# A change to a kernel

A Trainium2 kernel in raw Bass. Each change is traced through the code before it is run; then its result is given, and at the end why.

## The inputs

The reference program's inputs, by name, type and shape:

~~~text
L0_attn_x: float32 [8, 512, 128]
L0_attn_Wg: float32 [128, 128]
L0_attn_bg: float32 [128]
L0_attn_Wi: float32 [128, 128]
L0_attn_bi: float32 [128]
L0_attn_A: float32 [128]
L0_attn_Bp: float32 [128]
L0_attn_Cp: float32 [128]
L0_attn_Dp: float32 [128]
L0_attn_gamma: float32 [128]
L0_attn_beta: float32 [128]
L0_attn_Wfg: float32 [128, 128]
L0_attn_bfg: float32 [128]
L0_attn_Wfu: float32 [128, 128]
L0_attn_bfu: float32 [128]
L0_attn_Wfd: float32 [128, 128]
L0_attn_bfd: float32 [128]
L0_attn_Wo: float32 [128, 128]
L0_attn_bo: float32 [128]
L0_ffn_Wg: float32 [128, 12]
L0_ffn_Wup: float32 [12, 128, 512]
L0_ffn_bup: float32 [12, 512]
L0_ffn_Wdown: float32 [12, 512, 128]
L0_ffn_bdown: float32 [12, 128]
~~~

## The kernel

This version passes the check below. Parts that the changes do not touch are left out, as marked.

~~~python
from contextlib import ExitStack
import concourse.bass as bass
from concourse import mybir
F32 = mybir.dt.float32
BF16 = mybir.dt.bfloat16
F16 = mybir.dt.float16
U32 = mybir.dt.uint32
I32 = mybir.dt.int32
ALU = mybir.AluOpType
ACT = mybir.ActivationFunctionType
AX = mybir.AxisListType
P = 128
D = 128
HID = 512
C = HID // P
E = 12
EX = E + 1
K = 3
T = 4096
NTT = T // P
NS = NTT // 4
NPH = 4
SEQS = ((0, 1, 2, 3), (4, 5, 6, 7), (0, 1, 2), (3, 4, 5, 6, 7))
AT = tuple(4 * s[0] for s in SEQS)
NT = tuple(4 * len(s) for s in SEQS)
FULL = K * NT[0] + E
NTL = (FULL, K * NTT + E - 1 - FULL) + tuple((K * n * P + E * (P - 1)) // P for n in NT[2:])
NG = tuple((n + 3) // 4 for n in NTL)
TILE0 = tuple(sum(NTL[:n]) for n in range(NPH))
GROUP0 = tuple(sum(NG[:n]) for n in range(NPH))
MT, ML = max(NT), max(NTL)
HS = 3
FRONT = (HS, 3, 2, 3)
GA = tuple(-((E * (P - 1) - (K * (AT[1] * (n == 1) + 4 * f) - FULL * (n == 1)) * P) // P) // 4 for n, f in enumerate(FRONT))
NA = tuple(4 * g for g in GA)
GM = -((E * (P - 1) - K * NT[0] * P) // P) // 4
NM = 4 * GM
NF, NB = 4 * HS, NT[0] - 4 * HS
CAP = MT * P + P
ROWS = E * CAP + P
DXW = D + 4
DX = (D, D, D, DXW)
YROWS = (NTL[0] * P, (NTL[0] - NM + NTL[1]) * P, NTL[2] * P)
OUTSIDE = 1.0e5
NW = 3
NXL = 3
NYS = 4
NROW = 7
NR = 4
ZERO = NTT * P // 2
BEYOND = 16384.0
RSQRT_SEED = float(0x5F3759DF)
R2, R1, R0 = 0.375145406, -3.335914569, 5.001549558
COUNTS = "worked out on the chip from counts of at most a list's tokens"
TILES = [(n, k) for n in range(NPH) for k in range(NTL[n])]
GROUPS = [(n, g) for n in range(NPH) for g in range(NG[n])]
NI = len(TILES)
NSC = 8
def size(n, g):
    return min(4, NTL[n] - 4 * g)
def rank(s, p):
    return NS * p + s + 1
def listed(s, p):
    n = next(n for n in (2 * p, 2 * p + 1) if s in SEQS[n])
    return n, s - SEQS[n][0]
FIRST = [("P", "WC", 0), ("PA", "TF", 0), ("PA", "TF", 1), ("P", "L", 0), ("PA", "TF", 2), ("P", "L", 1), ("P", "L", 2),
         ("PA", "B", 0), ("A", "N", 0), ("A", "N", 1), ("A", "N", 2), ("PA", "TF", 3), ("P", "KA", 0),
         ("A", "KA", 0), ("A", "RS", 0), ("A", "GL", 0), ("P", "IA", 0), ("P", "L", 3)]
SECOND = [("P", "KB", 0, 1), ("V", "R3", 0, 1), ("A", "N", 3, 2), ("V", "R4", 0, 2), ("V", "R5", 0, 2), ("V", "R6", 0, 3),
          ("V", "R7", 0, 3), ("V", "R7", 1, 3), ("V", "R7", 2, 3), ("V", "R7", 3, 3), ("V", "R8", 3, 4), ("P", "IB", 0, 6), ("V", "R9", 0, 7), ("V", "R10", 0, 7),
          ("V", "R11", 0, 12)]
THIRD = [("V", "ST", 4, 4), ("V", "ST", 5, 5), ("V", "ST", 6, 6), ("V", "ST", 7, 7), ("V", "RT", 0, 8),
         ("PA", "T", 4, 5), ("PA", "T", 5, 6), ("PA", "T", 6, 7), ("PA", "T", 7, 8),
         ("PV", "L", 4, 6), ("PV", "L", 5, 7), ("PV", "L", 6, 8), ("PV", "L", 7, 9),
         ("A", "N", 4, 9), ("A", "N", 5, 10), ("A", "N", 6, 11), ("A", "N", 7, 12),
         ("V", "Q2", 0, 9), ("P", "KC", 0, 10), ("V", "Q3", 0, 11), ("V", "Q4", 0, 12), ("V", "Q5", 0, 13), ("V", "Q6", 0, 14),
         ("V", "Q7", 0, 15)]
THIRD += [("V", "Q8", s, 16 + s // 2) for s in range(NS)]
THIRD += [("V", "R8", s, 15 + s) for s in SEQS[1]]
THIRD += [("P", "IC", 0, 23), ("V", "Q10", 0, 24), ("V", "Q11", 0, 25), ("V", "Q12", 1, 28), ("V", "A1", 1, 29), ("V", "A2", 1, 29),
          ("V", "Q13", 1, 30), ("A", "Z", 1, 30), ("V", "Z1", 1, 31), ("V", "Z2", 1, 32), ("V", "Z3", 1, 33), ("V", "Y3", 1, 35)]
BIAS = [("V", "B3", 36), ("PA", "W0", 36), ("PAV", "W1", 38), ("S", "W1", 40)]
AHEAD = 4 * NXL
def scattered_by(g):
    if g < NM - 1:
        return max(0, 2 * (g - NM + 9))
    return 18 + max(0, (g - NM - 2) // 2)
SCATTERED = tuple(scattered_by(k + AHEAD) for k in range(NTL[0] - AHEAD))
CHAIN = [
# ... lines 90 to 113 left out
POOL = (("Y", 0), ("Y", 1), ("Y", 2), ("Y", 3), ("K", 0), ("K", 1), ("K", 2), ("Y", 4), ("Y", 5), ("Y", 6), ("Y", 7),
        ("K", 3), ("K", 4), ("K", 5), ("K", 6), ("K", 7))
TABLES_A = [("V", "A0", 0), ("V", "A1", 1), ("V", "A2", 2)]
TABLES_B = [("V", "Z0", 0), ("A", "Z", 1), ("V", "Z1", 1), ("V", "Z2", 2), ("V", "Z2'", 3), ("V", "Z3", 3), ("V", "Y0", 4), ("V", "Y1", 5),
            ("V", "Y2", 6), ("V", "Y3", 7)]
TABLES_AT = {2: (TILE0[1] + 38, TILE0[1] + 44), 3: (TILE0[1] + 87, TILE0[1] + 99)}
FETCHED = tuple(min(K * NT[2], 12 + k // 2) if k > 1 else 0 for k in range(NTL[3]))
LEFT = (K * (NT[3] - 4) * P + E * (P - 1)) // P
FINAL_AT = tuple(next(k + 8 for k in range(NTL[3]) if FETCHED[k] >= K * (t + 1)) for t in range(NT[2]))
def schedule():
    slots = {x: {i: [] for i in range(-1, NI)} for x in "PAVS"}
    def put(engines, i, kind, s, p):
        for x in engines:
            slots[x][i].append((kind, s, p))
    for engines, kind, s in FIRST:
        put(engines, -1, kind, s, 0)
    for engines, kind, s, at in SECOND + THIRD:
        put(engines, at, kind, s, 0)
    for engines, kind, at in BIAS:
        put(engines, at, kind, 0, 0)
    for s in range(NS):
        for engines, kind, at in CHAIN:
# ... lines 136 to 139 left out
        for engines, kind, at in TABLES_A:
            put(engines, a + at, kind, n, 0)
        for engines, kind, at in TABLES_B:
            put(engines, b + at, kind, n, 0)
        for x in range(E // 2):
            put("S", b + 2 + x, "P", n, x)
    for t in range(NT[2]):
        put("V", TILE0[3] + FINAL_AT[t], f"F{t % 4}", t // 4, 1)
    return slots
SLOTS = schedule()
RING = {"WC": 1, "B": 1, "T": 1, "L": 1, "K": 1, "KA": 1, "KB": 1, "IA": 1, "IB": 1, "KC": 1, "IC": 1, "A1": 1, "A2": 2, "A3": 1, "A4": 1,
        "A5": 2, "A7": 1, "W0": 1, "W1": 1}
DRAIN = {("KB", 0): "VR4", ("IB", 0): "VR9", ("KC", 0): "VQ3", ("IC", 0): "VQ10", ("T", 0): "AT", ("L", 0): "VL", ("K", 0): "VK", ("A1", 0): "AA1",
         ("A2", 0): "AA2", ("A2", 1): "VC1", ("A3", 0): "AA3", ("A4", 0): "AA4", ("A5", 0): "AA5", ("A5", 1): "VU5",
         ("A7", 0): "VA7"}
PLACE = {(x,) + step: i for x in "AV" for i in range(NI) for step in SLOTS[x][i]}
def emptied(now, step, u):
    by = DRAIN.get((step[0], u))
    return max(now, PLACE[(by[0], by[1:]) + step[1:]]) if by and now >= 0 else now
def downs(i):
    return [i - 2, i - 1, i] if i == NI - 1 else [i - 2] if i >= 2 else []
def next_group(i):
    n, k = TILES[i]
    if n == 0 and k < 8:
        return 2 if k == 7 else None
    if k == (2 if n else 3):
        return GROUP0[n] + 1
    if k and k % 4 == 0 and k // 4 + 1 < NG[n]:
        return GROUP0[n] + k // 4 + 1
    return None
def tables_next(i):
    n, k = TILES[i]
    if n == 0 and k in (2, 6):
        return k // 4 + 1
    if k == NTL[n] - 2 and n + 1 < NPH:
        return GROUP0[n + 1]
    return next_group(i) if n or k > 7 else None
def weights_next(i):
    n, k = TILES[i]
    if k == NTL[n] - 3 and n + 1 < NPH:
        return GROUP0[n + 1]
    if k in (1, 5) and (n == 0 or k == 1):
        return GROUP0[n] + k // 4 + 1
    return next_group(i) if k % 4 == 0 and (n or k > 7) else None
def singles(n):
    return 4 if n else 8
def single(n, j):
    return (4 * n + 4 if n else 0) + j
def firsts(i):
    n, k = TILES[i]
    if n == 0 and k < 3:
        return [(0, j) for j in ([0], [1], [2, 3])[k]], []
    if k == NTL[n] - 1 and n + 1 < NPH:
        return [], [(n + 1, 0)]
    return [], [(n, k + 1)] if (n or k >= 3) and k < singles(n) - 1 else []
def ring():
    used, last = {}, {}
    free, now, n = [0] * 4, -1, 0
    def take(step, count):
        nonlocal n
        for u in range(count):
            b = min(range(4), key=lambda x: (free[x], (x - n) % 4))
            used.setdefault(step, []).append((4 + b, last.get(b)))
            last[b] = (step, u)
            free[b] = emptied(now, step, u) + 1
            n = b + 1
    for i in range(-1, NI):
        now = i
        if i >= 0:
            for n0, j in firsts(i)[0] + firsts(i)[1]:
# ... lines 210 to 212 left out
        for step in SLOTS["P"][i]:
            take(step, RING.get(step[0], 0))
    return used, last
USED, LAST = ring()
AIR = 6
# ... lines 218 to 230 left out
    for kind, s in POOL:
# ... lines 232 to 241 left out
NTH = pool_dmas()
BY_PE = ((3, 0, 4), (5, 0, 4), (7, 0, 2))
class Tick:
    def __init__(self, sem):
        self.sem, self.n = sem, 0
    def on(self, i):
        i.then_inc(self.sem, 1)
        self.n += 1
        return self.n
def macaron_kernel(nc, a, out):
    with ExitStack() as ctx:
        def sb(name, shape, dt=F32):
            return ctx.enter_context(nc.sbuf_tensor(name, shape, dt))
        def sem(name):
            return ctx.enter_context(nc.semaphore(name))
        psum = [ctx.enter_context(nc.psum_tensor(f"ps{i}", [P, 512], F32)) for i in range(8)]
        HB, YB = psum[0:2], psum[2:4]
        xs = [None] + [nc.dram_tensor(f"xs{n}", [ROWS, DX[n]], F32, kind="Internal").ap() for n in range(1, NPH)]
        xna = nc.dram_tensor("xna", [1 + ZERO, D], F32, kind="Internal").ap()
        xnb = nc.dram_tensor("xnb", [1 + ZERO, D], F32, kind="Internal").ap()
        xnc = nc.dram_tensor("xnc", [1 + T, D], F32, kind="Internal").ap()
        ys = [nc.dram_tensor(f"ys{n}", [YROWS[n], D], F32, kind="Internal").ap() for n in range(NPH - 1)]
        yk = nc.dram_tensor("yk", [K * NT[3] * P, D], F32, kind="Internal").ap()
        WU, WD = sb("WU", [P, C, E * D]), sb("WD", [P, E, HID])
        WT = [sb(f"WT{i}", [P, C, D]) for i in range(NW)]
        BU = sb("BU", [P, E * C])
        BD = sb("BD", [P, E * D])
        X = sb("X", [P, NTT, D])
        XN = sb("XN", [P, NTT, DXW])
# ... lines 271 to 277 left out
        LT = sb("LT", [P, P], BF16)
# ... lines 279 to 289 left out
        V, IX, WHO = sb("V", [P, NTT, 8]), sb("IX", [P, NTT, 8], U32), sb("WHO", [P, NTT, K])
# ... lines 291 to 297 left out
        MK, SL = sb("MK", [P, NTT, E]), sb("SL", [P, NTT, E])
# ... lines 299 to 307 left out
        PI, PM = sb("PI", [P, NTT, K], I32), sb("PM", [P, NTT, K], I32)
        PF, TF = sb("PF", [P, NTT, K]), sb("TF", [P, NTT, K])
        SG = sb("SG", [P, NTL[0]], U32)
# ... lines 311 to 319 left out
        OH = OHf[:, 0:NR * K * 4 * E].rearrange("p (q k t e) -> p q k t e", k=K, t=4, e=E)
        M = [sb(f"M{c}", [P, E, 4], BF16) for c in range(NR)]
# ... lines 322 to 325 left out
        SY = [sb(f"SY{n}", [P, len(SEQS[n]), K, 4], U32) for n in range(NPH - 1)]
# ... lines 327 to 330 left out
        WK = sb("WK", [P, NTT, K])
        SX = [None] + [sb(f"SX{n}", [P, K, NT[n]], U32) for n in range(1, NPH)]
        RC = [None, None] + [sb(f"RC{n}", [P, 2, E]) for n in range(2, NPH)]
# ... lines 334 to 341 left out
        EF = [None] + [sb(f"EF{n}", [P, NTL[n]]) for n in range(1, NPH)]
# ... lines 343 to 350 left out
        YG = sb("YG", [P, 16, K, D])
        WY = WD[:, :, :].rearrange("p e n -> p (e n)").rearrange("p (t k d) -> p t k d", k=K, d=D)
        YL = [YG[:, 12:16]] + [YG[:, 4 * q:4 * q + 4] for q in range(3)] + [WY[:, 0:4]]
        PO = YG[:, :, :, :].rearrange("p t k d -> p (t k d)").bitcast(F16).rearrange("p (t k r) -> p t k r", k=K, r=P)
        TE = [b[:, :].bitcast(F16)[:, 0:4 * K * NA[0]].rearrange("p (t k i) -> p t k i", k=K, i=NA[0])
# ... lines 356 to 386 left out
        def drained(use):
            (kind, s, p), u = use
            r, c = rank(s, p), s + 1
            if kind == "X":
                n, g = GROUPS[s]
                return (s_xh0, single(n, 4 * g + p) + 1) if 4 * g < singles(n) else (s_xh, s - n - 1)
            return {"T": (s_te, r), "L": (s_m, r), "K": (s_sx, s + 2), "KA": (s_ck, 2), "KB": (s_sl0, 2),
                    "IA": (s_sg, 1), "IB": (s_sg, 2), "KC": (s_sl0, 3), "IC": (s_sg, 3), "A1": (s_e1, c), "A2": ((s_a2, c), (s_c1, 2 * c - 1))[u % 2],
                    "A3": (s_n3, c), "A4": (s_e4, c), "A5": ((s_a5, s_u5)[u % 2], c), "A7": (s_X, c), "W0": (s_wt, 1),
                    "W1": (s_wb, 2), "B": (s_bu, 1), "WC": (s_wc, 2)}[kind]
        def landing(j):
            return s_air[j % AIR], 16 * (j // AIR + 1)
        def landings(js):
            return [landing(max(j for j in js if j % AIR == r)) for r in sorted({j % AIR for j in js})]
        def through(j):
            return landings(range(max(0, j - AIR + 1), j + 1))
        def landed(m):
            n, g = GROUPS[m]
            if n == 0:
                return landings([NTH["x", k] for k in range(4 * g, 4 * g + size(n, g))])
            return [(s_xl[m % NXL], 16 * sum(size(*GROUPS[x]) for x in range(NG[0], m + 1)
                                             if x % NXL == m % NXL and GROUPS[x][1]))]
        def first_landed(n, x):
            return (s_x1[x], 16 * n) if n else landing(NTH["x", x])
        def turned(n, x):
            m, j = GROUP0[n] + x // 4, x % 4
            return (s_xp0, single(n, x) // 4 * 3 + j + 1) if j < 3 else (s_xp, m + 1)
        def tables_of(n, g):
            return (s_tab0, 1 + (g >= GA[0]) + (g >= GM)) if n == 0 else (s_taba, n) if g < GA[n] else (s_tab, n)
        def scattered(n, count):
            return through(NTH["s", n, 4 * K * count - 1])
        def gathered(n, ts):
            return landings([NTH["y", n, K * t + k] for t in ts for k in range(K)])
        def homes(n, g):
            return [(0, g)] + [(1, g - GM)] * (g >= GM) if n == 0 else [(1, NG[0] - GM + g)] if n == 1 else [(n, g)]
        def stored(m):
            n, g = GROUPS[m]
            if n < 3:
                return [(s_ys[m % NYS], 16 * sum(len(homes(*GROUPS[x])) * (2 if GROUPS[x][1] == NG[GROUPS[x][0]] - 1 else 1)
                                                 for x in range(m % NYS, m + 1, NYS)))]
            return landings([NTH["k", k] for k in range(4 * g, 4 * g + size(n, g))])
        def table(e, t, n, g, top):
            return nc.values_load_multi_w_load_instructions(
                t[n][0:1, 4 * g:4 * g + size(n, g)], engines=(e.engine,), min_val=0, max_val=top,
                skip_runtime_bounds_check_because=COUNTS)[1]
        block = ctx.enter_context(nc.Block())
        @block.sync
        def _(e):
            pad_at = {}
            def load_x(q):
                e.dma_start(X[:, 4 * q:4 * q + 4, :], xv[:, 4 * q:4 * q + 4, :]).then_inc(s_x[q], 16)
            def load_down(a0, b0):
                for x in range(a0, b0):
                    e.dma_start(WD[:, x, :].rearrange("p (c d) -> p c d", d=D),
                                a["ffn_Wdown"][x].rearrange("(c p) d -> p c d", p=P)).then_inc(s_wdn, 16)
# ... lines 442 to 460 left out
            def spread_rows(to, s, b, signal):
                at = 4 * P * s + (1 if s >= 4 else 0)
                e.dma_start(to[at:at + 4 * P * (b - s), :].rearrange("(t p) d -> p t d", p=P),
                            XN[:, 4 * s:4 * b, 0:D]).then_inc(signal, 16)
# ... lines 465 to 467 left out
            def load_rows(m):
# ... lines 469 to 478 left out
                e.wait_ge(s_xp, m - NXL + 1)
                if n == 3 and g >= NXL:
                    e.wait_ge(s_row, g - NXL + 1)
                for j in range(size(n, g)):
                    e.dma_start(xl[m % NXL][:, j, 0:DX[n]], xs[n][bass.ds(at[j], P), :]
                                ).then_inc(s_xl[m % NXL] if g else s_x1[j], 16)
            def pads(n, x):
                if x % 2 == 0:
                    e.wait_ge(s_ep, n)
                    _, at = nc.values_load_multi_w_load_instructions(
                        eP[n][0:1, 2 * x:2 * x + 4], engines=(e.engine,), min_val=0, max_val=E * CAP - P,
                        skip_runtime_bounds_check_because=COUNTS)
                    for j in range(4):
                        pad_at[j] = at[j]
                for j in (0, 1):
                    e.dma_start(xs[n][bass.ds(pad_at[2 * (x % 2) + j], P), :], pad[:, 0:DX[n]]).then_inc(s_pad[n], 16)
            def bias3():
                for n in range(3):
                    e.wait_ge(s_bp, 2 * n + 1)
                    e.dma_start(BO3[n:n + 1, :], bob[n][:]).then_inc(s_b3, 16)
            def store_y(m):
                n, g = GROUPS[m]
                e.wait_ge(s_Y, TILE0[n] + 4 * g + size(n, g))
                for to, at in homes(n, g):
                    e.dma_start(ys[to].rearrange("(j p) d -> p j d", p=P)[:, 4 * at:4 * at + size(n, g), :],
                                Ys[m % NYS][:, 0:size(n, g), :]).then_inc(s_ys[m % NYS], 16)
            def store(g, a=0, b=4):
                e.dma_start(ov[:, 4 * g + a:4 * g + b, :], X[:, 4 * g + a:4 * g + b, :]).then_inc(s_out, 16)
# ... lines 507 to 513 left out
            for i, (n, k) in enumerate(TILES):
# ... lines 515 to 526 left out
                for q in range(2):
                    if n == 3 and k == FINAL_AT[4 * q + 3] + 4:
                        e.wait_ge(s_fin, q + 1)
                        store(q)
                m = GROUP0[n] + k // 4
                if n and k % 4 == 0 and k // 4 + 2 < NG[n]:
                    load_rows(m + 2)
                if n < 3 and k % 4 == 2 and k >= 4:
                    store_y(m - 1)
                if n + 1 < NPH and k in (NTL[n] - 4, NTL[n] - 3):
                    load_rows(GROUP0[n + 1] + k - (NTL[n] - 4))
            def load_y(q):
                src = yk.rearrange("(p t k) d -> p t k d", t=NT[3], k=K)
                e.dma_start(YL[q], src[:, 4 * q:4 * q + 4, :, :]).then_inc(s_fy[q], 16)
# ... lines 541 to 566 left out
        def _(e):
# ... lines 568 to 603 left out
            def scatter_x(s, p, x):
                n, q = listed(s, p)
                t, k = 4 * q + x // K, x % K
                if x == 0:
                    e.wait_ge(s_xn, rank(s, p))
                    e.wait_ge(s_sx, s + 2 if p else 1)
                j = NTH["s", n, 4 * K * q + x]
                e.wait_ge(*landing(j - AIR))
                e.indirect_dma_start(
                    xs[n], bass.IndirectOffsetOnAxis(SX[n][:, k, t:t + 1], 0), XN[:, AT[n] + t, 0:DX[n]], None).then_inc(s_air[j % AIR], 16)
            def gather_y(n, t, k):
                s = SEQS[n][t // 4]
                if t == 0 and k == 0:
                    e.wait_ge(s_sy, n + 1)
                    for m in range(GROUP0[n + 1] - NYS, GROUP0[n + 1]):
                        for w in stored(m):
                            e.wait_ge(*w)
                before = 2 if n == 2 else s // 4
                if before and t % 4 == 0 and k == 0:
                    e.wait_ge(s_cb[s % 4], before)
                j = NTH["y", n, K * t + k]
# ... lines 625 to 628 left out
            def scatter_y(k):
                n, g = 3, k // 4
                e.wait_ge(s_Y, TILE0[n] + k + 1)
                e.wait_ge(s_row, g + 1)
                j = NTH["k", k]
                e.wait_ge(*landing(j - AIR))
                e.indirect_dma_start(
                    yk, bass.IndirectOffsetOnAxis(row[g % NROW][:, k % 4:k % 4 + 1], 0),
                    Ys[(GROUP0[n] + g) % NYS][:, k % 4, :], None,
                    bounds_check=k_top, oob_is_err=False).then_inc(s_air[j % AIR], 16)
# ... lines 639 to 667 left out
        def _(e):
            wd_at = {}
            def bank(step, u=0):
                b, before = USED[step][u]
                if before:
                    e.wait_ge(*drained(before))
                return psum[b]
            def turn4(ps, src):
                for j in range(4):
                    i = e.transpose(ps[:, j * P:(j + 1) * P], src[j], ident[:])
                return i
            def side(step):
# ... lines 680 to 682 left out
                if kind == "T":
                    e.wait_ge(*((s_X, c) if p else (s_x[s], 16)))
                    turn4(bank(step), [X[:, 4 * s + j, :] for j in range(4)]).then_inc(s_tp, 1)
                elif kind == "TF":
                    e.wait_ge(s_x[s], 16)
                    turn4(psum[s], [X[:, 4 * s + j, :] for j in range(4)]).then_inc(s_tp, 1)
# ... lines 689 to 695 left out
                elif kind == "L":
# ... lines 697 to 701 left out
                    i.then_inc(s_lg, 1)
                elif kind in ("KA", "KB", "KC"):
                    m, mc, t, at = {"KA": (MF1, MG1, NF, 1), "KB": (MF2, MG2, NB, 2), "KC": (MF3, MG3, NT[1], 3)}[kind]
                    e.wait_ge(s_m0, at)
                    ct = bank(step)
                    e.matmul(ct[:, 0:t * E].rearrange("p (t e) -> p t e", e=E), LT[:], m[:, :, :].rearrange("p e t -> p t e"),
                             start=True, stop=True)
                    e.matmul(ct[:, E:t * E].rearrange("p (t e) -> p t e", e=E), ones[:],
                             mc[:, :, 0:t - 1].rearrange("p e t -> p t e"), start=False, stop=True, skip_group_check=True)
                    if kind == "KC":
                        e.matmul(ct[:, (t + 1) * E:(t + 2) * E], ones[:], mc[:, :, 4 * FRONT[1] - 1], start=True, stop=True,
                                 skip_group_check=True)
                    e.matmul(ct[:, t * E:(t + 1) * E], ones[:], mc[:, :, t - 1], start=True, stop=True,
                             skip_group_check=True).then_inc(s_ct0, 1)
                elif kind in ("IA", "IB", "IC"):
                    inv = bank(step)
                    a, b, tiles, before = {"IA": (0, NA[0], NF, 0), "IB": (NA[0], NM, NT[0], HS),
                                           "IC": (NM, NTL[0], NTT, HS + 4)}[kind]
                    for t in range(tiles):
                        e.wait_ge(s_ot, before + t // 4 + 1)
                        e.wait_ge(*((s_os, t + 1) if t < NSC else (s_oh, t - NSC + 1)))
                        for k in range(K):
                            i = e.matmul(inv[:, 0:b - a], PO[:, t, k, :], TE[t // 4][:, t % 4, k, 0:b - a],
                                         start=(t == 0 and k == 0), stop=(t == tiles - 1 and k == K - 1))
                    i.then_inc(s_inv, 1)
                elif kind == "K":
                    e.wait_ge(s_m, r)
                    ct = bank(step)
                    e.matmul(ct[:, 0:4 * E].rearrange("p (t e) -> p t e", e=E), LT[:],
                             M[q][:, :, :].rearrange("p e t -> p t e"), start=True, stop=True)
                    e.matmul(ct[:, E:4 * E].rearrange("p (t e) -> p t e", e=E), ones[:],
                             MC[q][:, :, 0:3].rearrange("p e t -> p t e"), start=False, stop=True, skip_group_check=True)
                    e.matmul(ct[:, 4 * E:5 * E], ones[:], MC[q][:, :, 3], start=True, stop=True,
                             skip_group_check=True).then_inc(s_ct, 1)
                elif kind == "A1":
                    e.wait_ge(s_n1, c)
                    turn4(bank(step), xrq).then_inc(s_t1, 1)
                elif kind == "A2":
                    e.wait_ge(s_e1, c)
# ... lines 741 to 772 left out
            def turn_x(m):
                n, g = GROUPS[m]
                ps = bank(("X", m, 0))
                for w in landed(m):
                    e.wait_ge(*w)
                for j in range(size(n, g)):
                    i = e.transpose(ps[:, j * P:(j + 1) * P], xl[m % NXL][:, j, 0:D], ident[:])
                i.then_inc(s_xp, 1)
                e.wait_ge(*tables_of(n, g))
                for j, v in enumerate(table(e, eW, n, g, HID * (E - 1))):
                    wd_at[(m, j)] = v
            def turn_first(n, x):
                m, j = GROUP0[n] + x // 4, x % 4
                ps = bank(("X", m, j))
                e.wait_ge(*(first_landed(n, x)))
                e.transpose(ps[:, 0:P], xl[m % NXL][:, j, 0:D], ident[:]).then_inc(s_xp0 if j < 3 else s_xp, 1)
                if j == 0:
                    e.wait_ge(*tables_of(n, 0))
                    for y, v in enumerate(table(e, eW, n, x // 4, HID * (E - 1))):
                        wd_at[(m, y)] = v
            def warm(count):
                for _ in range(count):
                    e.transpose(HB[0][:, 0:P], ident[:], ident[:])
            def up(i):
                n, k = TILES[i]
                m, j = GROUP0[n] + k // 4, k % 4
                e.wait_ge(s_wt0, i + 1)
                e.wait_ge(*((s_xh, m - n - 1) if k >= singles(n) else (s_xh0, single(n, k) + 1)))
                if i >= 2:
                    e.wait_ge(s_h, i - 1)
                for c in range(C):
                    x = e.matmul(HB[i % 2][:, c * P:(c + 1) * P], WT[i % NW][:, c, :],
                                 xT[m % 2][:, j * P:(j + 1) * P], start=True, stop=True)
                x.then_inc(s_up, 1)
            def down(i):
                n, k = TILES[i]
                r = wd_at.pop((GROUP0[n] + k // 4, k % 4))
                e.wait_ge(s_h, i + 1)
                if i == 0:
                    e.wait_ge(s_wdn, 16 * E)
                if i >= 2:
                    e.wait_ge(s_Y, i - 1)
                for c in range(C):
                    x = e.matmul(YB[i % 2][:, 0:D], hT[i % 3][:, c * P:(c + 1) * P], WDf[:, bass.ds(r + c * P, P)],
                                 start=(c == 0), stop=(c == C - 1))
                x.then_inc(s_dn, 1)
            e.wait_ge(s_id, 1)
            warm(8)
            for step in SLOTS["P"][-1]:
                side(step)
                if step[0] == "B":
                    e.wait_ge(s_lt, 1)
                elif step[0] == "KA":
                    warm(16)
            warm(8)
            for i in range(NI):
                for n, j in firsts(i)[0]:
                    turn_first(n, j)
                up(i)
                for n, j in firsts(i)[1]:
                    turn_first(n, j)
                for x in downs(i):
                    down(x)
                if next_group(i) is not None:
                    turn_x(next_group(i))
                for step in SLOTS["P"][i]:
                    side(step)
            for x, (s, a0, b0) in enumerate(BY_PE):
                ps = psum[4 + x][:, 0:(b0 - a0) * D]
                e.wait_ge(*drained(LAST[x]))
                e.matmul(ps, ident[:], X[:, 4 * s + a0:4 * s + b0, :].rearrange("p t d -> p (t d)"), start=True, stop=False)
                for k in range(K):
                    e.wait_ge(s_fs, K * x + k + 1)
# ... lines 846 to 849 left out
        def _(e):
            b_at, wu_at = {}, {}
            def weights_at(m):
                n, g = GROUPS[m]
                e.wait_ge(*tables_of(n, g))
                for j, v in enumerate(table(e, eD, n, g, D * (E - 1))):
                    wu_at[(m, j)] = v
            def weight(i):
                n, k = TILES[i]
                if i >= NW:
                    e.wait_ge(s_up, i - NW + 1)
                e.activation(WT[i % NW][:], WU[:, :, bass.ds(wu_at.pop((GROUP0[n] + k // 4, k % 4)), D)], ACT.Copy
                             ).then_inc(s_wt0, 1)
            def side(step):
                kind, s, p = step
                q, r, c = s % NR, rank(s, p), s + 1
                xrq = [XN[:, 4 * s + j, 0:D] for j in range(4)]
                ps = [psum[b] for b, _ in USED.get(step, [])]
                if kind == "B":
                    e.wait_ge(s_but, 1)
                    e.activation(BU[:], ps[0][:, 0:E * C], ACT.Copy).then_inc(s_bu, 1)
                elif kind == "TF":
                    e.wait_ge(s_tp, s + 1)
                    e.activation(sT[q][:], psum[s][:], ACT.Copy).then_inc(s_te, 1)
# ... lines 874 to 920 left out
                elif kind == "W1":
                    e.wait_ge(s_wo, 1)
                    e.wait_ge(s_wb, 1)
                    e.activation(wfo[:], ps[0][:, 0:D], ACT.Copy, scale=0.5).then_inc(s_wb, 1)
                elif kind == "KA":
                    e.wait_ge(s_sl0, 1)
                    e.activation(CT[:, 0:NF, :].rearrange("p t e -> p (t e)"), ps[0][:, 0:NF * E], ACT.Copy).then_inc(s_ck, 1)
                    e.activation(c3[:], ps[0][:, NF * E:(NF + 1) * E], ACT.Copy).then_inc(s_ck, 1)
                elif kind == "RS":
                    for t in range(NSC):
                        e.wait_ge(s_or, t // 2 + 1)
                        e.activation(PO[:, t, :, :], PO[:, t, :, :], ACT.Copy, scale=tok[:, t:t + 1]).then_inc(s_os, 1)
                elif kind == "GL":
                    e.activation(gl[:], gl[:], ACT.Gelu)
                elif kind == "Z":
# ... lines 936 to 939 left out
            def turn_x(m):
                n, g = GROUPS[m]
                w = size(n, g) * P
                e.wait_ge(*tables_of(n, g))
                for j, v in enumerate(table(e, eB, n, g, C * (E - 1))):
                    b_at[(m, j)] = v
                e.wait_ge(s_xp, m + 1)
                if m >= 2:
                    turned_over(m - 2)
                e.activation(xT[m % 2][:, 0:w], psum[USED[("X", m, 0)][0][0]][:, 0:w], ACT.Copy).then_inc(s_xh, 1)
            def turned_over(m):
                n, g = GROUPS[m]
                e.wait_ge(s_up, TILE0[n] + 4 * g + size(n, g))
            def turn_first(n, x):
                m, j = GROUP0[n] + x // 4, x % 4
                if j == 0:
                    e.wait_ge(*tables_of(n, 0))
                    for y, v in enumerate(table(e, eB, n, x // 4, C * (E - 1))):
                        b_at[(m, y)] = v
                    if n:
                        turned_over(m - 2)
                e.wait_ge(*turned(n, x))
                e.activation(xT[m % 2][:, j * P:(j + 1) * P], psum[USED[("X", m, j)][0][0]][:, 0:P], ACT.Copy
                             ).then_inc(s_xh0, 1)
            def gelu(i):
                n, k = TILES[i]
                b = b_at.pop((GROUP0[n] + k // 4, k % 4))
                e.wait_ge(s_up, i + 1)
                if i >= 3:
                    e.wait_ge(s_dn, i - 2)
                for c in range(C):
                    x = e.activation(hT[i % 3][:, c * P:(c + 1) * P], HB[i % 2][:, c * P:(c + 1) * P], ACT.Gelu,
                                     bias=BU[:, bass.ds(b + c, 1)])
                x.then_inc(s_h, 1)
            for q in (1, 3):
                e.dma_start(X[:, 4 * q:4 * q + 4, :], xv[:, 4 * q:4 * q + 4, :]).then_inc(s_x[q], 16)
            for step in SLOTS["A"][-1]:
                side(step)
            e.wait_ge(s_bu, 1)
            weights_at(0)
            e.wait_ge(s_wup, 16 * E)
            for i in range(NW):
                weight(i)
            for i in range(NI):
                n, k = TILES[i]
                if i == 0:
                    turn_first(0, 0)
                if k < singles(n) - 1:
                    turn_first(n, k + 1)
                if i == 0:
                    side(("Z", 0, 0))
                if k == NTL[n] - 1 and n + 1 < NPH:
                    turn_first(n + 1, 0)
                gelu(i)
                if k < 2 and n:
                    m = GROUP0[n] - 1
                    g, last = NG[n - 1] - 1, size(n - 1, NG[n - 1] - 1) - 1
                    a, b = (0, last) if k == 0 else (last, last + 1)
                    e.wait_ge(s_Y, TILE0[n] - 1 + k)
                    for to, at in homes(n - 1, g):
                        e.dma_start(ys[to].rearrange("(j p) d -> p j d", p=P)[:, 4 * at + a:4 * at + b, :],
                                    Ys[m % NYS][:, a:b, :]).then_inc(s_ys[m % NYS], 16)
                if weights_next(i) is not None:
                    weights_at(weights_next(i))
                if i + NW < NI:
                    weight(i + NW)
                if next_group(i) is not None:
                    turn_x(next_group(i))
                for step in SLOTS["A"][i]:
                    side(step)
            def weighted(x):
                s, a0, b0 = BY_PE[x]
                e.wait_ge(s_fy[s - 3], 16)
                for k in range(K):
                    for j in range(a0, b0):
                        y = YL[s - 3][:, j, k, :]
                        i = e.activation(y, y, ACT.Copy, scale=WK[:, 4 * s + j, k:k + 1])
                    i.then_inc(s_fs, 1)
            def summed(x):
                s, a0, b0 = BY_PE[x]
                e.wait_ge(s_fp, x + 1)
                e.activation(X[:, 4 * s + a0:4 * s + b0, :].rearrange("p t d -> p (t d)"), psum[4 + x][:, 0:(b0 - a0) * D],
                             ACT.Copy).then_inc(s_fe, 1)
# ... lines 1023 to 1029 left out
        def _(e):
            dv = Tick(s_dv)
            bd_at = {}
            def stat(t, src):
                dv.on(e.bn_stats(st6[:, t, :], src))
            def spread(a, b):
                e.wait_ge(s_dv, dv.n)
                for t in range(a, b):
                    i = e.bn_aggr(mv[:, t, :], st6[:, t, :])
                dv.on(i)
                e.wait_ge(s_dv, dv.n)
# ... lines 1041 to 1060 left out
            def norm(s, eps, signal):
                spread(4 * s, 4 * s + 4)
                root(4 * s, 4 * s + 4, eps, signal)
            def combine(t):
                x = X[:, t, :]
                for w in gathered(2, [t]):
                    e.wait_ge(*w)
                for k in range(K):
                    i = e.scalar_tensor_tensor(x, YG[:, t, k, :], WK[:, t, k:k + 1], x, ALU.mult, ALU.add)
                    dv.on(i)
                    e.wait_ge(s_dv, dv.n)
            def combine2(s, a):
# ... lines 1073 to 1075 left out
                for k in range(K):
                    for j in (t, t + 1):
# ... lines 1078 to 1080 left out
                        i = e.scalar_tensor_tensor(x, YG[:, j % 16, k, :], WK[:, j, k:k + 1], x, ALU.mult, ALU.add)
                        if k == K - 1 and j % 4 == 3:
                            i.then_inc(s_cb[s % 4], 1)
                        else:
# ... lines 1085 to 1088 left out
                stat(t + 1, X[:, t + 1, :])
            def side(step):
                kind, s, p = step
                q, r, c = s % NR, rank(s, p), s + 1
# ... lines 1093 to 1101 left out
                elif kind == "RT":
                    spread(NT[0], NTT)
                    root(NT[0], NTT, 1e-5, s_l0)
                elif kind == "L" and p == 0:
                    chosen(s)
                elif kind == "L":
# ... lines 1108 to 1110 left out
                    for j in range(4):
                        i = e.max(v[:, j, :], lg[:, j * E:(j + 1) * E])
                    dv.on(i)
                    e.wait_ge(s_dv, dv.n)
# ... lines 1115 to 1162 left out
                    dv.on(e.tensor_tensor_scan(sT[q][:], vec["A"][:, 0:1].to_broadcast([P, 512]), tg[q][:], 0.0,
                                               ALU.mult, ALU.add))
# ... lines 1165 to 1213 left out
            def tables(kind, n):
# ... lines 1215 to 1234 left out
                elif kind == "Z0":
# ... lines 1236 to 1240 left out
                    e.tensor_copy(eP[n][:], last[0:1, :]).then_inc(s_ep, 1)
                    dv.on(e.scalar_tensor_tensor(don[:], rem[:], 0.0, nfa[:], ALU.max, ALU.min))
                    above(nte, cnt, MT)
                    if n == 3:
# ... lines 1245 to 1336 left out
            def above(tiles, of, count):
                g = gt[:, :, 0:count]
                dv.on(e.tensor_tensor(
                    g, of[:, 0:E].rearrange("p (e o) -> p e o", o=1).to_broadcast([P, E, count]),
                    ioc[:, 0:count].rearrange("p (o t) -> p o t", o=1).to_broadcast([P, E, count]), ALU.is_gt))
                e.wait_ge(s_dv, dv.n)
                dv.on(e.tensor_reduce(tiles[:, 0:E], g, AX.X, ALU.add))
                e.wait_ge(s_dv, dv.n)
            def experts(n, ends, a, b):
                dv.on(e.tensor_tensor(
                    ge[:, a:b], iotl[:, a:b].rearrange("p (i o) -> p i o", o=1).to_broadcast([P, b - a, E]),
                    ends[:, 0:E].rearrange("p (o e) -> p o e", o=1).to_broadcast([P, b - a, E]), ALU.is_ge))
                e.wait_ge(s_dv, dv.n)
                dv.on(e.tensor_reduce(EF[n][:, a:b], ge[:, a:b], AX.X, ALU.add))
            def steps(n, a, b):
                dv.on(e.tensor_tensor(
                    ge[0:1, a:b], ge[0:1, a:b], stp[0:1, :].rearrange("p (o e) -> p o e", o=1).to_broadcast([1, b - a, E]),
                    ALU.mult))
                dv.on(e.tensor_scalar(ei[:, a:b], EF[n][:, a:b], float(E - 1), None, ALU.min))
                e.wait_ge(s_dv, dv.n - 1)
                dv.on(e.tensor_reduce(RF[:, a:b], ge[0:1, a:b], AX.X, ALU.add))
                e.wait_ge(s_dv, dv.n)
            def entries(n, a, b):
                dv.on(e.scalar_tensor_tensor(RR[:, a:b], iotl[0:1, a:b], float(P), RF[:, a:b], ALU.mult, ALU.subtract))
                e.tensor_scalar(eB[n][:, a:b], ei[0:1, a:b], float(C), None, ALU.mult)
                e.tensor_scalar(eD[n][:, a:b], ei[0:1, a:b], float(D), None, ALU.mult)
                e.tensor_scalar(eW[n][:, a:b], ei[0:1, a:b], float(HID), None, ALU.mult)
                e.wait_ge(s_dv, dv.n)
            def by_choice(to, of):
                dv.on(e.tensor_tensor(
                    tk4[:].rearrange("p q k t e -> p (q k t) e"), OH[:, 0:3].rearrange("p q k t e -> p (q k t) e"),
                    of[:, :].rearrange("p (o e) -> p o e", o=1).to_broadcast([P, 3 * K * 4, E]), ALU.mult))
                e.wait_ge(s_dv, dv.n)
                dv.on(e.tensor_reduce(to[:], tk4[:], AX.X, ALU.add))
                e.wait_ge(s_dv, dv.n)
            def chosen(q):
                lg = psum[USED[("L", q, 0)][0][0]]
                e.wait_ge(s_lg, q + 1)
                for j in range(4):
                    i = e.max(V[:, 4 * q + j, :], lg[:, j * E:(j + 1) * E])
                dv.on(i)
                e.wait_ge(s_dv, dv.n)
                for j in range(4):
                    i = e.max_index(IX[:, 4 * q + j, :], V[:, 4 * q + j, :], lg[:, j * E:(j + 1) * E])
                i.then_inc(s_m, 1)
            def stats(q):
                e.wait_ge(s_x[q], 16)
                for t in range(4 * q, 4 * q + 4):
                    stat(t, X[:, t, :])
            def choices(a, b):
                dv.on(e.tensor_copy(WHO[:, a:b], IX[:, a:b, 0:K]))
                e.wait_ge(s_dv, dv.n)
                dv.on(e.tensor_tensor(
                    OH16[:, a:b].rearrange("p t k e -> p (t k) e"),
                    WHO[:, a:b].rearrange("p t (k o) -> p (t k) o", o=1).to_broadcast([P, (b - a) * K, E]),
                    ioe[:, 0:E].rearrange("p (o e) -> p o e", o=1).to_broadcast([P, (b - a) * K, E]), ALU.is_equal))
                e.wait_ge(s_dv, dv.n)
                dv.on(e.tensor_tensor(M16a[:, a:b], OH16[:, a:b, 0, :], OH16[:, a:b, 1, :], ALU.add))
                e.wait_ge(s_dv, dv.n)
            def by_token(of, t):
                return of[:, :].rearrange("p (o e) -> p o e", o=1).to_broadcast([P, t, E])
            def spots(a, b):
                for k in range(K):
                    i = e.tensor_tensor(tk16[:, a:b, k, :], OH16[:, a:b, k, :], SL[:, a:b, :], ALU.mult)
                dv.on(i)
                e.wait_ge(s_dv, dv.n)
                dv.on(e.tensor_reduce(PS[:, a:b].rearrange("p t k -> p (t k)"),
                                      tk16[:, a:b].rearrange("p t k e -> p (t k) e"), AX.X, ALU.add))
                e.wait_ge(s_dv, dv.n)
            def parts(b):
                dv.on(e.tensor_copy(PI[:, 0:b], PS[:, 0:b]))
                e.wait_ge(s_dv, dv.n)
                dv.on(e.tensor_scalar(PM[:, 0:b], PI[:, 0:b], P - 1, None, ALU.bitwise_and))
                e.wait_ge(s_dv, dv.n)
                dv.on(e.tensor_copy(PF[:, 0:b], PM[:, 0:b]))
                e.wait_ge(s_dv, dv.n)
                dv.on(e.tensor_tensor(TF[:, 0:b], PS[:, 0:b], PF[:, 0:b], ALU.subtract))
                e.wait_ge(s_dv, dv.n)
            def tile_hot(q, a, b):
                e.tensor_tensor(
                    TE[q][:, :, :, 0:b - a].rearrange("p t k i -> p (t k) i"),
                    iotp[:, a:b].rearrange("p (o i) -> p o i", o=1).to_broadcast([P, 4 * K, b - a]),
                    TF[:, 4 * q:4 * q + 4].rearrange("p t k -> p (t k)").rearrange("p (n o) -> p n o", o=1).to_broadcast(
                        [P, 4 * K, b - a]), ALU.is_equal).then_inc(s_ot, 1)
            def row_pair(t):
                e.tensor_tensor(
                    PO[:, t:t + 2, :, :].rearrange("p t k r -> p (t k) r"),
                    iop[:].rearrange("p (o r) -> p o r", o=1).to_broadcast([P, 2 * K, P]),
                    PF[:, t:t + 2].rearrange("p t k -> p (t k)").rearrange("p (n o) -> p n o", o=1).to_broadcast(
                        [P, 2 * K, P]), ALU.is_equal).then_inc(s_or, 1)
            def row_hot(a, b):
                for t in range(a, b):
                    for k in range(K):
                        i = e.tensor_scalar(PO[:, t, k, :], iop[:], PF[:, t, k:k + 1], tok[:, t:t + 1], ALU.is_equal, ALU.mult)
                    i.then_inc(s_oh, 1)
            def counted(m, run, mc, a, b):
                choices(a, b)
                dv.on(e.tensor_tensor(m[:].rearrange("p e t -> p t e"), M16a[:, a:b], OH16[:, a:b, 2, :], ALU.add))
                e.wait_ge(s_dv, dv.n)
                e.tensor_tensor_scan(mc[:].rearrange("p e t -> p (e t)"), run[:].rearrange("p e t -> p (e t)"),
                                     m[:].rearrange("p e t -> p (e t)"), 0.0, ALU.mult, ALU.add).then_inc(s_m0, 1)
            def first_table(ends, a, b, then=None):
                def passed(to, ends):
                    dv.on(e.tensor_tensor(
                        ge[0:1, a:b], iotl[0:1, a:b].rearrange("p (i o) -> p i o", o=1).to_broadcast([1, b - a, E]),
                        ends[0:1, 0:E].rearrange("p (o e) -> p o e", o=1).to_broadcast([1, b - a, E]), ALU.is_ge))
                    e.wait_ge(s_dv, dv.n)
                    dv.on(e.tensor_reduce(to[:, a:b], ge[0:1, a:b], AX.X, ALU.add))
                    e.wait_ge(s_dv, dv.n)
# ... lines 1446 to 1458 left out
            def first():
# ... lines 1460 to 1470 left out
                stats(HS)
                ct = psum[USED[("KA", 0, 0)][0][0]]
                e.wait_ge(s_ct0, 1)
                dv.on(e.tensor_scalar(cnt[:, 0:E], ct[:, NF * E:(NF + 1) * E], -float(P - 1), None, ALU.add))
# ... lines 1475 to 1497 left out
                parts(NF)
                for t in range(0, NSC, 2):
                    row_pair(t)
                for q in range(HS):
                    tile_hot(q, 0, NA[0])
                row_hot(NSC, NF)
                e.wait_ge(s_inv, 1)
                e.tensor_scalar(SG[:, 0:NA[0]], psum[USED[("IA", 0, 0)][0][0]][:, 0:NA[0]], float(ZERO), None, ALU.add
                                ).then_inc(s_sg, 1)
                first_table(enda, 0, NA[0])
# ... lines 1508 to 1514 left out
            def second(kind, s):
                if kind == "R3":
                    ct = psum[USED[("KB", 0, 0)][0][0]]
                    e.wait_ge(s_ct0, 2)
                    e.wait_ge(s_ck, 2)
# ... lines 1520 to 1522 left out
                    dv.on(e.tensor_scalar(cnt[:, 0:E], c4[:], -float(P - 1), None, ALU.add))
                    dv.on(e.scalar_tensor_tensor(don1[:], rem[:], 0.0, nfa[:], ALU.max, ALU.min))
                    e.wait_ge(s_dv, dv.n)
                    above(wB, cnt, NT[0])
# ... lines 1527 to 1530 left out
                    dv.on(e.tensor_scalar(limw[:], wB[:, 0:E], float(P), None, ALU.mult))
                elif kind == "R4":
                    ct = psum[USED[("KB", 0, 0)][0][0]]
                    e.wait_ge(s_dv, dv.n)
                    dv.on(e.tensor_tensor(basB[:], endB[:], wB[:], ALU.subtract))
# ... lines 1536 to 1550 left out
                    dv.on(e.scalar_tensor_tensor(SL[:, 0:NT[0]], MK2, BEYOND, SL[:, 0:NT[0]], ALU.mult, ALU.add))
                elif kind == "R5":
                    e.wait_ge(s_dv, dv.n)
                    spots(0, NT[0])
                elif kind == "R6":
                    parts(NT[0])
                elif kind == "R7":
# ... lines 1558 to 1564 left out
                elif kind == "R10":
                    first_table(endB, NA[0], NM)
                elif kind == "R11":
                    weights(0)
                elif kind == "Q2":
# ... lines 1570 to 1585 left out
                elif kind == "Q4":
# ... lines 1587 to 1592 left out
                    e.wait_ge(s_dv, dv.n)
                    dv.on(e.scalar_tensor_tensor(don2[:], rem[:], 0.0, remB[:], ALU.max, ALU.min))
                    e.wait_ge(s_dv, dv.n)
                    above(nte, cnt, NTT)
                    above(donW, c7, NTT)
                    dv.on(e.tensor_tensor(don2[:], don2[:], don1[:], ALU.add))
                    dv.on(e.tensor_tensor(donW[:], donW[:], donC[:], ALU.max))
                    e.wait_ge(s_dv, dv.n)
                    dv.on(e.tensor_tensor(remC[:], donC[:], don2[:], ALU.subtract))
# ... lines 1602 to 1617 left out
                    e.wait_ge(s_dv, dv.n - 2)
                    dv.on(e.scalar_tensor_tensor(don4[:], rem[:], 0.0, remW[:], ALU.max, ALU.min))
                    e.wait_ge(s_dv, dv.n)
                    dv.on(e.tensor_tensor(don4[:], don4[:], donC[:], ALU.add))
# ... lines 1622 to 1689 left out
            def hops(bases, to):
                dv.on(e.scalar_tensor_tensor(to[:], bases[:], float(P), cap[:], ALU.mult, ALU.subtract))
                e.wait_ge(s_dv, dv.n)
                dv.on(e.tensor_tensor(to[:, 0:E], to[:, 0:E], c4[:], ALU.add))
                e.wait_ge(s_dv, dv.n)
                dv.on(e.tensor_tensor(stp[:], to[:, 1:EX], to[:, 0:E], ALU.subtract))
            def logits(n):
                a, t = AT[n], NT[n]
                dv.on(e.tensor_tensor(dV[:, 0:t], V[:, a:a + t, 0:K], V[:, a:a + t, 0:1].to_broadcast([P, t, K]), ALU.subtract))
                e.wait_ge(s_dv, dv.n)
                e.tensor_tensor(dV[:, 0:t], dV[:, 0:t], nr[:, a:a + t].rearrange("p (t o) -> p t o", o=1).to_broadcast([P, t, K]),
                                ALU.mult).then_inc(s_dV, 1)
            def weights(n):
                a, t = AT[n], NT[n]
                e.wait_ge(s_eV, n + 1)
                dv.on(e.tensor_reduce(sV[:, 0:t], eV[:, 0:t], AX.X, ALU.add))
                e.wait_ge(s_dv, dv.n)
                dv.on(e.reciprocal(rV[:, 0:t], sV[:, 0:t]))
                e.wait_ge(s_dv, dv.n)
                dv.on(e.scalar_tensor_tensor(
                    WK[:, a:a + t], eV[:, 0:t], 0.5, rV[:, 0:t].rearrange("p (t o) -> p t o", o=1).to_broadcast([P, t, K]),
                    ALU.mult, ALU.mult))
            def turn_x(m):
                n, g = GROUPS[m]
                k = size(n, g)
                e.wait_ge(*tables_of(n, g))
                for j, v in enumerate(table(e, eD, n, g, D * (E - 1))):
                    bd_at[(m, j)] = v
# ... lines 1718 to 1738 left out
            def bias_down(i):
                n, k = TILES[i]
                e.wait_ge(s_dn, i + 1)
                m = GROUP0[n] + k // 4
                if k % 4 == 0 and m >= NYS:
                    for w in stored(m - NYS):
                        e.wait_ge(*w)
                e.tensor_tensor(Ys[m % NYS][:, k % 4, :], YB[i % 2][:, 0:D], BD[:, bass.ds(bd_at.pop((m, k % 4)), D)],
                                ALU.add).then_inc(s_Y, 1)
# ... lines 1748 to 1778 left out
            for i in range(NI):
# ... lines 1780 to 1783 left out
                if TILES[i] == (3, 1):
                    rows(GROUP0[3])
                elif TILES[i][0] == 3 and next_group(i) is not None:
                    rows(next_group(i))
                for step in SLOTS["V"][i]:
                    side(step)
            def last(s, a, b):
                y = YL[s - 3]
                e.wait_ge(s_fy[s - 3], 16)
                for k in range(K):
                    for j in range(a, b):
                        if k:
                            e.wait_ge(s_dv, dv.n - (b - a - 1))
                        i = e.scalar_tensor_tensor(X[:, 4 * s + j, :], y[:, j, k, :], WK[:, 4 * s + j, k:k + 1],
                                                   X[:, 4 * s + j, :], ALU.mult, ALU.add)
                        if k == K - 1 and j == b - 1:
                            i.then_inc(s_fin, 1)
                        else:
# ... lines 1802 to 1805 left out
_ATTN = ["Wg", "bg", "Wi", "bi", "A", "Bp", "Cp", "Dp", "gamma", "beta", "Wfg", "bfg", "Wfu", "bfu", "Wfd", "bfd",
         "Wo", "bo"]
_INS = ["L0_attn_x"] + [f"L0_attn_{n}" for n in _ATTN] + [f"L0_ffn_{n}" for n in ("Wg", "Wup", "bup", "Wdown", "bdown")]
def kernel(**inputs):
# ... lines 1810 to 1815 left out
    for name in _INS:
# ... lines 1817 to 1819 left out
        args[key] = nc.dram_tensor(f"in_{name}_dram", x.shape, _mybir.dt.from_np(x.dtype), kind="ExternalInput").ap()
    out = nc.dram_tensor("out_0_dram", (8, 512, 128), _mybir.dt.float32, kind="ExternalOutput").ap()
# ... lines 1822 to 1825 left out
~~~

## The check

Each version is built for the chip and then run in the instruction-level simulator with its race detector on. The run must end, and the outputs must be finite and agree with the reference within bounds. A version can fail by a data race, a semaphore race, a deadlock, NaN or inf, wrong values, a read of memory that it has not written, or a refusal by the build. The simulator fills memory that was never written with NaN and refuses most reads of bytes that still belong to an earlier tile.

## Change 1, to the kernel above

~~~diff
--- before.py
+++ after.py
@@ -65,10 +65,11 @@
     return n, s - SEQS[n][0]
 FIRST = [("P", "WC", 0), ("PA", "TF", 0), ("PA", "TF", 1), ("P", "L", 0), ("PA", "TF", 2), ("P", "L", 1), ("P", "L", 2),
          ("PA", "B", 0), ("A", "N", 0), ("A", "N", 1), ("A", "N", 2), ("PA", "TF", 3), ("P", "KA", 0),
-         ("A", "KA", 0), ("A", "RS", 0), ("A", "GL", 0), ("P", "IA", 0), ("P", "L", 3)]
-SECOND = [("P", "KB", 0, 1), ("V", "R3", 0, 1), ("A", "N", 3, 2), ("V", "R4", 0, 2), ("V", "R5", 0, 2), ("V", "R6", 0, 3),
+         ("A", "KA", 0), ("A", "RS", 0), ("A", "GL", 0), ("P", "IA", 0), ("P", "L", 3),
+         ("P", "KB", 0)]
+SECOND = [("V", "R3", 0, 1), ("A", "N", 3, 2), ("V", "R4", 0, 2), ("V", "R5", 0, 2), ("V", "R6", 0, 3),
           ("V", "R7", 0, 3), ("V", "R7", 1, 3), ("V", "R7", 2, 3), ("V", "R7", 3, 3), ("V", "R8", 3, 4), ("P", "IB", 0, 6), ("V", "R9", 0, 7), ("V", "R10", 0, 7),
-          ("V", "R11", 0, 12)]
+          ("A", "Z", 0, 10), ("V", "R11", 0, 14)]
 THIRD = [("V", "ST", 4, 4), ("V", "ST", 5, 5), ("V", "ST", 6, 6), ("V", "ST", 7, 7), ("V", "RT", 0, 8),
          ("PA", "T", 4, 5), ("PA", "T", 5, 6), ("PA", "T", 6, 7), ("PA", "T", 7, 8),
          ("PV", "L", 4, 6), ("PV", "L", 5, 7), ("PV", "L", 6, 8), ("PV", "L", 7, 9),
@@ -719,6 +720,8 @@
                                            "IC": (NM, NTL[0], NTT, HS + 4)}[kind]
                     for t in range(tiles):
                         e.wait_ge(s_ot, before + t // 4 + 1)
+                        if kind == "IA" and t > NSC:
+                            warm(2)
                         e.wait_ge(*((s_os, t + 1) if t < NSC else (s_oh, t - NSC + 1)))
                         for k in range(K):
                             i = e.matmul(inv[:, 0:b - a], PO[:, t, k, :], TE[t // 4][:, t % 4, k, 0:b - a],
@@ -817,14 +820,17 @@
                                  start=(c == 0), stop=(c == C - 1))
                 x.then_inc(s_dn, 1)
             e.wait_ge(s_id, 1)
-            warm(8)
+            warm(16)
             for step in SLOTS["P"][-1]:
+                if step[0] == "KB":
+                    warm(44)
                 side(step)
                 if step[0] == "B":
                     e.wait_ge(s_lt, 1)
+                elif step[:2] == ("TF", 3):
+                    warm(12)
                 elif step[0] == "KA":
-                    warm(16)
-            warm(8)
+                    warm(52)
             for i in range(NI):
                 for n, j in firsts(i)[0]:
                     turn_first(n, j)
@@ -986,8 +992,6 @@
                     turn_first(0, 0)
                 if k < singles(n) - 1:
                     turn_first(n, k + 1)
-                if i == 0:
-                    side(("Z", 0, 0))
                 if k == NTL[n] - 1 and n + 1 < NPH:
                     turn_first(n + 1, 0)
                 gelu(i)
~~~

### Trace

1. The diff, hunk by hunk.
- FIRST/SECOND: PE step `KB` moves from slot 1 to the end of the pre-loop slot -1. The V steps R3 (slot 1) and R4 (slot 2) stay. ACT `Z` for list 0 goes to slot 10, and `R11` moves from V slot 12 to 14. USED/LAST (PSUM banks 4 to 7) are recomputed by `ring()`. Among the semaphores touched: s_m0, s_ct0, s_sl0, s_eV.
- `IA`: `warm(2)` is added for t > 8. It writes psum[0][:, 0:128].
- PE prologue: `warm(16)` at the start, `warm(44)` before KB, `warm(12)` after TF 3, `warm(52)` after KA; the last `warm(8)` is gone.
- ACT loop: the inline `side(("Z", 0, 0))` at i == 0 is removed.

2. Warm transposes. Could one overwrite psum[0] while ACT still reads TF 0's result? ACT copies with `e.activation(sT[q][:], psum[s][:], ACT.Copy).then_inc(s_te, 1)`. The new transposes after the first 16 come behind L 0, L 1 and L 2 on PE, and L works on the sT copy; the wait inside L (lines 697 to 701) is left out. There is also a printed ordering: B's bank wait and later steps do not name s_te, so this place rests on the L lines. The first 16 precede TF 0 on the same engine, and the Trainium skill's TensorE page says matmuls start and complete in program order.

3. Could `warm(2)` inside IA disturb the open accumulation? IA accumulates in one of banks 4 to 7, and warm writes bank 0. The Trainium skill's PSUM page limits the clearing of bits to the bank that is written, so IA's sum survives. `up(0)` later starts bank 0 with `start=True` on PE itself.

4. `Z` for list 0. ACT presumably makes eV from dV there (lines 936 to 939 left out). The consumer is `weights(0)`, with `e.wait_ge(s_eV, n + 1)`, now at V slot 14, after ACT slot 10. The next Z, for list 1, is at ACT slot 30, so the order of s_eV values is kept. V reaching slot 14 needs PE progress that ACT's slot 10 does not hold up.

5. KB's inputs. PE now waits `e.wait_ge(s_m0, 2)` before its loop. The first V step that consumes KB, R3, is V's first listed step, and no V step is listed for slots -1 or 0. The second `counted` therefore lies in V's unscheduled code before R3 (lines 1460 to 1514 partly left out). The logits it needs come from L 3, which PE issues just before KB. Nothing printed makes that wait depend on later PE work.

6. Bank assignment with KB at slot -1. In `ring()`, `emptied` returns `now` when `now` is -1, so `free[b]` stays 0 for every pre-loop user and the choice is round robin. The PE steps of slot -1 that have a RING count go as follows (b stands for psum[4 + b]):
- WC b0, L 0 b1, L 1 b2, L 2 b3, B b0, KA b1, IA b2, L 3 b3, KB b0 (before: B).
- After KB, n = 1, free = [0, 0, 0, 0], and `last[0]` is KB.
So the drain entry `("KB", 0): "VR4"` no longer reserves the bank until V slot 2. Before the change, KB had `now` = 1 and its free value became PLACE(VR4) + 1 = 3.

7. Which step next takes psum[4]? Lines 210 to 212 are left out, but `turn_first` reads `USED[("X", m, j)]`, so each single takes one bank in the order of the `firsts` loop. X has no DRAIN entry, so its free value is i + 1.
- i = 0: X(0,0), n = 1: b1 (before KA). free = [0, 1, 0, 0], n = 2.
- i = 1: X(0,1): b2 (before IA). free = [0, 1, 2, 0], n = 3. No PE step is left in slot 1.
- i = 2: `firsts(2)` is [(0, 2), (0, 3)]. X(0,2): the least is 0, at b3 and b0, and b3 is nearer: b3 (before L 3). Then free = [0, 1, 2, 3], n = 4.
- X(0,3): b0 is the sole minimum, and its predecessor is KB.
In the old order KB sat in b2 at i = 1 with free 3, and X(0,3) got b0 from X(0,0).

8. The wait that PE meets at i = 2. `turn_first(0, 3)` calls `bank(("X", 0, 3))`, whose `drained(before)` for KB is `(s_sl0, 2)`. It sits in `for n, j in firsts(i)[0]: turn_first(n, j)`, ahead of `up(2)` and ahead of `for x in downs(i): down(x)`, where `downs(2)` = [0]. No `down` is issued at i = 0 or 1, so s_dn is 0 while PE waits.

9. Who raises s_sl0 to 2? R4's increment is in left-out lines (1536 to 1550), but R4 opens with `ct = psum[USED[("KB", 0, 0)][0][0]]`, and the table names VR4 as KB's drain. R4 is in V slot 2, run by the `for step in SLOTS["V"][i]: side(step)` at the end of V's iteration 2.

10. Does V reach slot 2 without PE's `down(0)`? `bias_down(0)` begins with `e.wait_ge(s_dn, 1)`. The printed end of V's loop body holds only `rows` and the side steps, so the calls of `bias_down` must be in lines 1780 to 1783, ahead of the side steps. Those lines are left out. If they follow `downs(i)`, as PE does, V waits for s_dn >= 1 at i = 2, ahead of R4. If V called `bias_down(i)` directly it would stop even sooner, at i = 0. Only a lag of three tiles or more would let R4 run first.

11. The cycle: PE at X(0,3) waits for s_sl0 >= 2; V, in `bias_down(0)` before R4, waits for s_dn >= 1; that increment is on the `down(0)` that PE issues after X(0,3). ACT cannot break it: its `turn_first(0, 3)` waits for s_xp >= 1, from the same blocked transpose. No timing alters this, since each engine issues its own stream in order.

12. Weighing. The warm transposes and the move of Z show no fault that comes earlier, apart from what the left-out L lines decide. The reuse of KB's bank by X(0,3) is a static consequence of `emptied` ignoring drains at slot -1, and makes PE wait for a V step that itself stands behind PE's first down-projection. One unseen link is the place of `bias_down` in V's loop. The forecast is a deadlock at tile 2.

Verdict before the run: it deadlocks (chance of passing: 8 in 100).

### Result

The version deadlocked.

~~~text
DeadlockException: Deadlock detected!
simulate(): machine quiescent with 6 timeline(s) still parked — deadlock:
  Core 0: PE waits for DVE, DVE waits for PE.
  Core 0: PE is stuck at I-3893 (EventSemaphore, just before kernel.py:791): s_sl0 (Sem146) is 1 and must be >= 2. DVE I-23177 (TensorTensor, kernel.py:1540) would add 1, but comes 4 instructions after I-29695, where DVE is stuck; 1 more instruction would add to it.
  Core 0: DVE is stuck at I-29695 (FusedRegOps, just before kernel.py:1750): s_dn (Sem181) is 0 and must be >= 1. PE I-3929 (Matmult, kernel.py:819) would add 1, but comes 15 instructions after I-3893, where PE is stuck; 224 more instructions would add to it.
  Core 0: PL is stuck at I-1928 (EventSemaphore, just before kernel.py:602): s_xp (Sem176) is 0 and must be >= 1. PE I-3894 (Matmult, kernel.py:791) would add 1, but comes 1 instruction after I-3893, where PE is stuck; 56 more instructions would add to it.
  Core 0: SP is stuck at I-122 (DMACopy, kernel.py:464): s_xn (Sem126) is 3 and must be >= 4. ACT I-13679 (Activation, kernel.py:898) would add 1, but comes 14 instructions after I-13641, where ACT is stuck; 12 more instructions would add to it.
  Core 0: ACT is stuck at I-13641 (Activation, kernel.py:968): s_xp (Sem176) is 0 and must be >= 1. PE I-3894 (Matmult, kernel.py:791) would add 1, but comes 1 instruction after I-3893, where PE is stuck; 56 more instructions would add to it.
~~~

## Trying a fix

Steps 6 to 11 found it: PE awaits s_sl0 (1, must be >= 2); DVE, four instructions before R4's increment, awaits s_dn (0, must be >= 1). `emptied` must reserve KB's bank until R4; moving KB back would undo the change. Other slot -1 drains have no loop entry.

~~~diff
--- before.py
+++ after.py
@@ -157,5 +157,6 @@
 def emptied(now, step, u):
     by = DRAIN.get((step[0], u))
-    return max(now, PLACE[(by[0], by[1:]) + step[1:]]) if by and now >= 0 else now
+    key = (by[0], by[1:]) + step[1:] if by else None
+    return max(now, PLACE[key]) if by and (now >= 0 or key in PLACE) else now
 def downs(i):
     return [i - 2, i - 1, i] if i == NI - 1 else [i - 2] if i >= 2 else []
~~~

KB's bank is now free at 3, so X(0,3) takes X(0,0)'s bank and PE reaches `down(0)`. X(0,6) meets KB's bank at tile 5, after `down(0)` to `down(2)`, so V can pass R4. The new risk is that later bank choices shift, though each still waits for its predecessor; hand counting to tile 8 shows no cycle. A race hidden by the deadlock, in the moved Z, remains possible. A pass is likely. Chance of passing: 86 in 100.

The patched version passed the check.

The run confirms that reserving KB's bank until R4 ends the deadlock and that the moves of KB and Z and the warm transposes pass together; none was run alone, and nothing was run on a chip. The patch cures the fault and gives up no printed part of the change. "Other slot -1 drains have no loop entry", and the count to tile 8, rest partly on left-out CHAIN lines, and the count also on lines 210 to 212 of `ring()`.

## Why change 1 failed

The rule is that each engine issues its own stream in order, so a PSUM bank must not pass to a step that stands ahead of the work its drain depends on. It comes from `ring()`, which fixes the banks when the kernel is built, and from the wait that `bank(step)` puts before each reuse. In the original kernel KB ran at slot 1, so `now >= 0` held and its drain was counted.

A chip would hang too (not run): the Trainium skill's hang page lists unsatisfiable semaphore waits as a cause.

The trace in hindsight. Steps 6 to 8 decided it and hold: KB's bank counted as free at 0, X(0,3) taking it, and PE waiting there before `down(0)`. The bank recount agrees for both the old and the new order. Step 10 rested on left-out lines for where `bias_down` is called, and step 9 for R4's increment; the message bears out both. It also confirms step 11's ACT wait. Step 5's doubt about KB's inputs is settled, since PE got past KB. Step 2 announces a printed ordering and names none. Step 4's last sentence does not hold as written: V's slot 14 needs `down(12)`, which waits for the `s_h` of ACT's `gelu(12)`, behind ACT's slot 10. That order puts `R11` after Z; it makes no cycle as long as Z waits only for earlier work, which lines 936 to 939 decide. The doubts of steps 2 and 4 are answered by the patched version's check in the simulator, which settles nothing about a chip.

To carry over. When a step moves in a statically allocated PSUM ring, into the pre-loop slot or elsewhere, rerun the allocator by hand: find which step inherits each bank whose order changed, and check that the engine draining it is not waiting, directly or through another engine, on work behind that step.
